# A change to a kernel

A Trainium2 kernel in raw Bass. Each change is traced through the code before it is run; then its result is given, and at the end why.

## The inputs

From the reference program:

~~~python
kernel_name = 'mk_adaln_ffn_d2_seqx_r4_35e4f6'
~~~

The reference program's inputs, by name, type and shape:

~~~text
x: float32 [8, 256, 1024]
itok_B_1_14: int32 [8]
itok_B_1_7: int32 [8]
L0_cond_weight: float32 [16, 1024, 1024]
L0_ffn_gamma: float32 [1024]
L0_ffn_beta: float32 [1024]
L0_ffn_w1: float32 [1024, 1024]
L0_ffn_b1: float32 [1024]
L0_ffn_w3: float32 [1024, 1024]
L0_ffn_b3: float32 [1024]
L1_cond_weight: float32 [1024, 1024]
L1_cond_bias: float32 [1024]
L1_cond_lora_a_weights: float32 [8, 16, 1024]
L1_cond_lora_b_weights: float32 [8, 1024, 16]
L1_cond_scaling_factors: float32 [8]
L1_ffn_W_res: float32 [16, 1024]
L1_ffn_W_pre: float32 [4, 1024]
L1_ffn_W_post: float32 [4, 1024]
L1_ffn_H_res_base: float32 [4, 4]
L1_ffn_H_pre_base: float32 [4]
L1_ffn_H_post_base: float32 [4]
L1_ffn_gate: float32 [1]
L1_ffn_W_branch: float32 [256, 256]
~~~

## The kernel

This version passes the check below. Parts that the changes do not touch are left out, as marked.

~~~python
from contextlib import ExitStack
import concourse.bass as bass
from concourse import mybir
F32 = mybir.dt.float32
F32R = mybir.dt.float32r
BF16 = mybir.dt.bfloat16
I32 = mybir.dt.int32
ALU = mybir.AluOpType
ACT = mybir.ActivationFunctionType
AX = mybir.AxisListType
P = 128
LN_EPS = 1e-5
# ... lines 13 to 18 left out
def adaln_ffn(nc, x_tok, x_tr, cond_w, ids_cond, ids_lora, gamma, beta, w1, b1, w3, b3, base_w, base_w_nat,
              lora_a, lora_bt, lora_b_nat, bias_row, bias_col, scaling, head_w, head_base, gate, branch_w, out):
    NB, _, NTOK, D = x_tok.shape
    KC = D // P
    PAIRS = KC // 2
    S = NTOK * P
# ... lines 25 to 36 left out
    HALF = NB // 2
# ... lines 38 to 44 left out
    def wait(eng, sem, n):
        if isinstance(n, int) and n <= 0:
            return
        eng.wait_ge(sem, n)
    with ExitStack() as ctx:
# ... lines 50 to 62 left out
        def sem(name):
            return ctx.enter_context(nc.semaphore(name))
        PS = ctx.enter_context(nc.psum_tensor("PS", [P, 8, H2], F32))
        T_BANK, O_BANK, LL_BANK, LG_BANK = 4, 6, 6, 7
# ... lines 67 to 69 left out
        xT_hi = sb("xT_hi", [P, KC, S], F32R)
        xT_lo = sb("xT_lo", [P, KC, S], F32R)
# ... lines 72 to 79 left out
        gate_c = sb("gate_c", [P, 4], F32)
# ... lines 81 to 87 left out
        vecs = sa("vecs", [P, 6, D], F32)
# ... lines 89 to 130 left out
        my = [sb(f"my{i}", [P, D], F32)[:, :] for i in range(MIX)]
        mr = [sb(f"mr{i}", [P, D], F32) for i in range(MIX)]
        dg = [sb(f"dg{i}", [P, NR, P], F32) for i in range(2)]
        rest.close()
        part_w.close()
        ny = [sb_in(ctx, f"ny{i}", [P, D], F32) for i in range(GROUP)]
        nr = [sb_in(ctx, f"nr{i}", [P, D], F32) for i in range(GROUP)]
        hflat = [h[:, :, :, :].rearrange("p t i j -> p (t i j)") for h in hres]
        vec_ld, ids_ld, ones_set = sem("vec_ld"), sem("ids_ld"), sem("ones_set")
        id_zero, id_set = sem("id_zero"), sem("id_set")
        misc_ld, wb_split, b_set, b_ld = sem("misc_ld"), sem("wb_split"), sem("b_set"), sem("b_ld")
        st_ld = [sem(f"st_ld{i}") for i in range(ST)]
        st_max, st_inv, st_q, st_T, st_ev = sem("st_max"), sem("st_inv"), sem("st_q"), sem("st_T"), sem("st_ev")
        swst, swld = sem("swst"), sem("swld")
        v_mm, v_sb, v_T, v_hi, v_lo = sem("v_mm"), sem("v_sb"), sem("v_T"), sem("v_hi"), sem("v_lo")
        c_mm, c_sb, c_st = sem("c_mm"), sem("c_sb"), sem("c_st")
        wld = [sem(f"wld{i}") for i in range(PAIRS)]
        whi_done, wlo_done, l0_pair, l0_evac = sem("whi_done"), sem("wlo_done"), sem("l0_pair"), sem("l0_evac")
        ln_step, ln_sqrt, q1_done, q2_done = sem("ln_step"), sem("ln_sqrt"), sem("q1_done"), sem("q2_done")
        t1_done, e1_done, m1_done, o1_done = sem("t1_done"), sem("e1_done"), sem("m1_done"), sem("o1_done")
        t3_done, e3_done, m3_done, o3_done = sem("t3_done"), sem("e3_done"), sem("m3_done"), sem("o3_done")
        g_pre, g_act, g_step = sem("g_pre"), sem("g_act"), sem("g_step")
        xr_ld, xb3_done, x1_done = sem("xr_ld"), sem("xb3_done"), sem("x1_done")
        x1_st = [sem(f"x1_st{t}") for t in range(NTOK)]
        x1n_ld = [sem(f"x1n_ld{t}") for t in range(NTOK)]
        xt_done, xh_done, xl_done = sem("xt_done"), sem("xh_done"), sem("xl_done")
        a_ld, a_hi, a_lo, e_ld, e_hi, e_lo = sem("a_ld"), sem("a_hi"), sem("a_lo"), sem("e_ld"), sem("e_hi"), sem("e_lo")
        ll_done, f_done, ls_done = sem("ll_done"), sem("f_done"), sem("ls_done")
        l1_done, lg_done, y_ev, ss_done = sem("l1_done"), sem("lg_done"), sem("y_ev"), sem("ss_done")
        hd_step, hd_sqrt, hd_exp, xp_step = sem("hd_step"), sem("hd_sqrt"), sem("hd_exp"), sem("xp_step")
        xpT_done, xph_done, xpl_done, br_done = sem("xpT_done"), sem("xph_done"), sem("xpl_done"), sem("br_done")
        xrb_ld, rr_done = sem("xrb_ld"), sem("rr_done")
        y_st = [sem(f"y_st{t}") for t in range(NTOK)]
        r_st = [sem(f"r_st{t}") for t in range(NTOK)]
        sk_step, sk_exp = sem("sk_step"), sem("sk_exp")
        k_step = [sem(f"k_step{i}") for i in range(2)]
        my_ld = [sem(f"my_ld{i}") for i in range(MIX)]
        o_st = [sem(f"o_st{i}") for i in range(MIX)]
        dg_done, pm_done, pm_ev, mx_acc = sem("dg_done"), sem("pm_done"), sem("pm_ev"), sem("mx_acc")
        n_ld = [sem(f"n_ld{i}") for i in range(GROUP)]
        n_st = sem("n_st")
        b_zero = sem("b_zero")
        gate_step, gate_exp = sem("gate_step"), sem("gate_exp")
# ... lines 174 to 184 left out
        def _(sp):
            sp.dma_start(ids[0:1, 0, :], ids_cond).then_inc(ids_ld, 16)
            sp.dma_start(ids[0:1, 1, :], ids_lora).then_inc(ids_ld, 16)
            def load_w(s, pr):
                a = sp.value_load(ids[0:1, 0, bass.ds(s, 1)], min_val=0, max_val=cond_w.shape[0] - 1)
                if s == HALF:
                    sp.wait_ge(wlo_done, pr + 1)
                else:
                    wait(sp, l0_pair, (s - 1) * PAIRS + pr + 1)
                src = cond_w[bass.ds(a, 1), :, 2 * pr:2 * pr + 2, :].rearrange("a p c n -> (a p) c n")
                sp.dma_start(w_raw[pr][:, :, :], src).then_inc(wld[pr], 16)
                xs = x_tr[s:s + 1, :, 2 * pr:2 * pr + 2, :].rearrange("a p c n -> (a p) c n")
                sp.dma_start(x_raw[pr][:, :, :], xs).then_inc(wld[pr], 16)
            def load_base(pr):
                sp.wait_ge(l0_pair, (HALF - 1) * PAIRS + pr + 1)
                sp.dma_start(w_raw[pr][:, :, :], base_w[:, 2 * pr:2 * pr + 2, :]).then_inc(wld[pr], 16)
# ... lines 201 to 213 left out
            def load_xres(s):
                wait(sp, x1_done, NTOK * s)
                sp.dma_start(xres[:, :, :], x_tok[bass.ds(s, 1), :, :, :].rearrange("a p t n -> (a p) t n")).then_inc(xr_ld, 16)
            def store_x1(s, t):
                sp.wait_ge(x1_done, NTOK * s + t + 1)
                sp.dma_start(x1_dram[bass.ds(NTOK * s + t, 1), :, :].rearrange("a p n -> (a p) n"),
                             x1buf[t][:, :]).then_inc(x1_st[t], 16)
            load_stage(0)
            load_stage(1)
            sp.wait_ge(ids_ld, 32)
# ... lines 224 to 250 left out
            load_w(2, 2)
# ... lines 252 to 254 left out
            load_w(2, 3)
            load_nat(6)
            load_nat(7)
            def step_a(s):
                load_w(s + 1, 0)
                load_w(s + 1, 1)
                store_x1(s - 2, 0)
                load_w(s + 1, 2)
                store_x1(s - 2, 1)
                load_w(s + 1, 3)
                load_xres(s - 1)
# ... lines 266 to 279 stand in the diff
                    step_a_base(s)
                else:
                    step_a(s)
            sp.wait_ge(c_sb, 2)
# ... lines 284 to 292 stand in the diff
                sp.dma_start(x1n[t][:, :], x1_dram[bass.ds(NTOK * b + t, 1), :, :].rearrange("a p n -> (a p) n")
                             ).then_inc(x1n_ld[t], 16)
            def load_lora(b):
                a = sp.value_load(ids[0:1, 1, bass.ds(b, 1)], min_val=0, max_val=NA - 1)
                wait(sp, a_lo, b)
                sp.dma_start(a_st[:, :, :], lora_a[bass.ds(a, 1), :, :, :].rearrange("a p c r -> (a p) c r")).then_inc(a_ld, 16)
                wait(sp, e_lo, b)
                for r in (0, 32, 64):
                    sp.dma_start(estage[r:r + RANK, 0:D], lora_bt[bass.ds(a, 1), :, :].rearrange("a r n -> (a r) n")).then_inc(e_ld, 16)
                    sp.dma_start(estage[r:r + RANK, D:D + NH], c_dram[bass.ds(a, 1), :, :].rearrange("a r n -> (a r) n")).then_inc(e_ld, 16)
                    sp.dma_start(e_scale[r:r + RANK, :], scaling[bass.ds(a, 1), :].to_broadcast([RANK, 1])).then_inc(e_ld, 16)
            def load_xr(b):
                for t in range(NTOK):
                    wait(sp, r_st[t], 16 * b)
# ... lines 307 to 318 left out
            def step_b(b, first=False, last=False):
                if not first:
                    store_y(b - 1)
                if not last:
                    for t in range(NTOK):
                        load_x1n(b + 1, t)
                    load_lora(b + 1)
# ... lines 326 to 332 stand in the diff
            store_x1(NB - 2, 1)
            load_xres(NB - 1)
            for t in range(NTOK):
                load_x1n(1, t)
            sp.wait_ge(b_set, 1)
            for r in (RANK, 32 + RANK, 64 + RANK):
                sp.dma_start(estage[r:r + 1, 0:D], bias_row).then_inc(b_ld, 16)
                sp.dma_start(estage[r:r + 1, D:D + NH], cb_dram).then_inc(b_ld, 16)
            sp.dma_start(wbst[:, :, :], branch_w).then_inc(b_ld, 16)
            load_lora(0)
            store_x1(NB - 1, 0)
            store_x1(NB - 1, 1)
# ... lines 345 to 359 left out
            sp.wait_ge(wlo_done, PAIRS)
            for j in range(MIX):
                load_mix(j)
            sp.wait_ge(l1_done, 4 * NB)
# ... lines 364 to 390 left out
        def _(pool):
            nc.gpsimd.memset(ident[:, :], 0.0).then_inc(id_zero, 1)
            pool.wait_ge(id_zero, 1)
            nc.gpsimd.affine_select(out=ident[:, :], in_=ident[:, :], compare_op=ALU.not_equal, fill=1.0,
                                    base=0, pattern=[[-1, P]], channel_multiplier=1).then_inc(id_set, 1)
            def split_lo(pr):
                pool.wait_ge(whi_done, pr + 1)
                nc.gpsimd.tensor_tensor(w_lo[pr][:, :, :], w_raw[pr][:, :, :], w_hi[pr][:, :, :],
                                        ALU.subtract).then_inc(wlo_done, 1)
            def add_b3(s):
                pool.wait_ge(xr_ld, 16 * (s + 1))
                for t in range(NTOK):
                    nc.gpsimd.tensor_tensor(xres[:, t, :], xres[:, t, :], vecs[:, V_B3, :], ALU.add).then_inc(xb3_done, 1)
            pool.wait_ge(vec_ld, 16 * 4)
            for s in range(HALF - 2):
                add_b3(s)
            split_lo(0)
            split_lo(1)
            add_b3(HALF - 2)
            split_lo(2)
            split_lo(3)
            for s in range(HALF - 1, NB):
                add_b3(s)
            def lora_lo(b):
                pool.wait_ge(a_hi, b + 1)
                nc.gpsimd.tensor_tensor(av_lo[:, :, 0:RANK], a_st[:, :, :], av_hi[:, :, 0:RANK],
                                        ALU.subtract).then_inc(a_lo, 1)
# ... lines 418 to 420 left out
        def _(act):
            def split_hi(pr):
                act.wait_ge(wld[pr], 32 * HALF + 16)
                nc.scalar.activation(w_hi[pr][:, :, :], w_raw[pr][:, :, :], ACT.Copy).then_inc(whi_done, 1)
# ... lines 425 to 431 left out
            def evac_l0(s, t):
                act.wait_ge(l0_pair, PAIRS * (s + 1))
                wait(act, t1_done, 4 * (s - 1) + 2 * t + 2)
                nc.scalar.activation(hbuf[t][:, :].rearrange("p (b n) -> p b n", b=2), PS[:, 2 * t:2 * t + 2, :],
                                     ACT.Copy).then_inc(l0_evac, 1)
# ... lines 437 to 440 left out
            def quant1(s, t):
                act.wait_ge(ln_step, LN_OPS * (NTOK * s + t + 1))
                nc.scalar.activation(hbuf[t][:, :], hbuf[t][:, :], ACT.Identity, bias=round_c[:, 0:1],
                                     scale=lnst[:, t, 9:10]).then_inc(q1_done, 1)
# ... lines 445 to 451 left out
            def evac_T(s, t, which):
                done, ev = (t1_done, e1_done) if which == 1 else (t3_done, e3_done)
                if which == 1:
                    wait(act, m3_done, 4 * (s - 1) + 2 * t + 2)
                else:
                    act.wait_ge(m1_done, 4 * s + 2 * t + 2)
                for h in range(2):
                    act.wait_ge(done, 4 * s + 2 * t + h + 1)
                    nc.scalar.activation(qT[t][:, 4 * h:4 * h + 4, :],
                                         PS[:, T_BANK + h, :].rearrange("p (c n) -> p c n", c=4),
                                         ACT.Identity, bias=round_c[:, 1:2]).then_inc(ev, 1)
            act.wait_ge(ones_set, 1)
            for m in range(KC):
                evac_stage(m)
                if m == 3:
                    for v, src in ((V_GAMMA, gamma), (V_BETA, beta)):
# ... lines 468 to 475 stand in the diff
                act.dma_start(vecs[:, v, :], src.to_broadcast([P, D])).then_inc(vec_ld, 16)
            ln_root(0, 0)
            evac_stage(KC)
            evac_stage(KC + 1)
            quant1(0, 0)
            evac_stage(KC + 2)
            evac_stage(KC + 3)
            ln_root(0, 1)
            evac_T(0, 0, 1)
            quant1(0, 1)
            evac_stage(KC + 4)
            evac_stage(KC + 5)
            evac_T(0, 1, 1)
            gelu(0, 0)
            quant2(0, 0)
            gelu(0, 1)
            quant2(0, 1)
            evac_l0(1, 0)
# ... lines 494 to 499 stand in the diff
            def composites_1():
                act.wait_ge(v_mm, KC)
                nc.scalar.activation(vsb[0:NH, :].rearrange("p (b n) -> p b n", b=2), PS[0:NH, O_BANK:O_BANK + 2, :],
                                     ACT.Copy).then_inc(v_sb, 1)
            def composites_2():
                act.wait_ge(c_mm, 2)
                nc.scalar.activation(csb[:, 0, :], PS[:, O_BANK, 0:NH], ACT.Copy).then_inc(c_sb, 1)
                nc.scalar.activation(csb[0:1, 1, :], PS[0:1, O_BANK, NH:2 * NH], ACT.Copy).then_inc(c_sb, 1)
                act.wait_ge(v_T, 1)
# ... lines 509 to 527 stand in the diff
                evac_T(s - 1, 1, 1)
                gelu(s - 1, 0)
                quant2(s - 1, 0)
                if s == HALF - 1:
# ... lines 532 to 549 stand in the diff
                nc.scalar.activation(av_hi[:, :, 0:RANK], a_st[:, :, :], ACT.Copy).then_inc(a_hi, 1)
            def stack_hi(b):
                act.wait_ge(e_ld, 16 * 9 * (b + 1))
                wait(act, l1_done, 4 * b)
                wait(act, lg_done, b)
                nc.scalar.activation(es[0:LZ, :], estage[:, :], ACT.Copy, scale=e_scale[:, 0:1]).then_inc(e_hi, 1)
            def evac_ll(b):
                act.wait_ge(ll_done, b + 1)
                nc.scalar.activation(fbuf[:, :], PS[:, LL_BANK, 0:S], ACT.Copy)
                nc.scalar.activation(ls[0:RANK, :], PS[0:RANK, LL_BANK, 0:S], ACT.Copy)
                nc.scalar.activation(ls[32:32 + RANK, :], PS[0:RANK, LL_BANK, 0:S], ACT.Copy).then_inc(f_done, 1)
            def evac_y(b, t):
                for h in range(2):
                    act.wait_ge(l1_done, 4 * b + 2 * t + h + 1)
                    wait(act, y_st[t], 16 * b)
                    nc.scalar.activation(y[t][:, h * H2:(h + 1) * H2], PS[:, 2 * t + h, :], ACT.Copy).then_inc(y_ev, 1)
# ... lines 566 to 571 left out
            def head_exp(b):
                act.wait_ge(hd_step, HD_OPS * b + 11)
                nc.scalar.activation(hp[:, :, :, :], sm[:, :, :, :], ACT.Exp).then_inc(hd_exp, 1)
            def evac_xp(b):
                act.wait_ge(xpT_done, b + 1)
# ... lines 577 to 588 stand in the diff
            evac_T(NB - 1, 1, 1)
            for t in range(NTOK):
                gelu(NB - 1, t)
                quant2(NB - 1, t)
            for t in range(NTOK):
                evac_T(NB - 1, t, 3)
            def step_b(b, first=False, last=False):
# ... lines 596 to 601 left out
                if not last:
                    lora_hi(b + 1)
                    evac_xT(b + 1, 0)
# ... lines 605 to 611 left out
            nc.scalar.activation(wb_hi[:, :, :], wbst[:, :, :], ACT.Copy).then_inc(wb_split, 1)
            lora_hi(0)
            def exponentials(g):
                act.wait_ge(sk_step, SK_OPS * g + 2)
                nc.scalar.activation(hres[g][:, :, :, :], skz[:, :, :, :], ACT.Exp, scale=INV_TAU).then_inc(sk_exp, 1)
# ... lines 617 to 619 left out
                nc.scalar.activation(hres[g][:, :, :, :], hres[g][:, :, :, :], ACT.Exp).then_inc(sk_exp, 1)
# ... lines 621 to 628 left out
            def diagonals(k):
                g, j = (0, k) if k < GROUP else (1, k - GROUP + BY_DVE)
                wait(act, pm_done, k - 1)
# ... lines 632 to 636 left out
            def evac_mix(k):
# ... lines 638 to 640 left out
                nc.scalar.activation(to[:, :].rearrange("p (b n) -> p b n", b=2), PS[:, b:b + 2, :], ACT.Copy).then_inc(pm_ev, 1)
# ... lines 642 to 656 left out
        def _(pe):
            pe.wait_ge(id_set, 1)
            def l0(s, pr):
                pe.wait_ge(wld[pr], 32 * s + 32 + (16 if s >= HALF else 0))
                if pr == 0:
                    wait(pe, l0_evac, NTOK * s)
                for c in range(2):
                    for t in range(NTOK):
                        for h in range(2):
                            mm = pe.matmul(PS[:, 2 * t + h, :], x_raw[pr][:, c, t * P:(t + 1) * P],
                                           w_raw[pr][:, c, h * H2:(h + 1) * H2],
                                           start=(pr == 0 and c == 0), stop=(pr == PAIRS - 1 and c == 1))
                mm.then_inc(l0_pair, 1)
            def stage_T(m):
                pe.wait_ge(st_q, m + 1)
                for h in range(2):
                    if m == KC + 4:
                        pe.wait_ge(e1_done, h + 1)
                    elif m == KC + 6:
                        pe.wait_ge(e1_done, 2 + h + 1)
                    else:
                        wait(pe, st_ev, 2 * (m - 1) + h + 1)
                    for c in range(4):
                        tr = pe.transpose(PS[:, T_BANK + h, c * P:(c + 1) * P],
                                          stage[m][:, (4 * h + c) * P:(4 * h + c + 1) * P], ident[:, :])
                    tr.then_inc(st_T, 1)
            def t_bank_free(s, t, which, h):
                if which == 1 and s == 0:
# ... lines 685 to 691 stand in the diff
                elif which == 1:
                    wait(pe, e3_done, 4 * (s - 1) + 2 + h + 1)
                else:
                    pe.wait_ge(e1_done, 4 * s + 2 + h + 1)
            def o_bank_free(s, t, which, h):
                if t == 1:
                    pe.wait_ge(o1_done if which == 1 else o3_done, 4 * s + h + 1)
                elif which == 1:
                    wait(pe, o3_done, 4 * (s - 1) + 2 + h + 1)
                else:
                    pe.wait_ge(o1_done, 4 * s + 2 + h + 1)
            def transposes(s, t, which):
                q, done, src = (q1_done, t1_done, hbuf) if which == 1 else (q2_done, t3_done, gbuf)
                pe.wait_ge(q, NTOK * s + t + 1)
                for h in range(2):
                    t_bank_free(s, t, which, h)
                    for c in range(4):
                        tr = pe.transpose(PS[:, T_BANK + h, c * P:(c + 1) * P],
                                          src[t][:, (4 * h + c) * P:(4 * h + c + 1) * P], ident[:, :])
                    tr.then_inc(done, 1)
            def product(s, t, which):
                ev, done, wq = (e1_done, m1_done, w1q) if which == 1 else (e3_done, m3_done, w3q)
                pe.wait_ge(ev, 4 * s + 2 * t + 2)
                for h in range(2):
                    o_bank_free(s, t, which, h)
                    for c in range(KC):
                        mm = pe.matmul(PS[:, O_BANK + h, :], qT[t][:, c, :], wq[:, c, h * H2:(h + 1) * H2],
                                       start=(c == 0), stop=(c == KC - 1))
                    mm.then_inc(done, 1)
# ... lines 721 to 740 left out
            def composites_1():
                pe.wait_ge(misc_ld, 5 * 16)
# ... lines 743 to 762 left out
            def step_a(s):
                transposes(s - 2, 0, 3)
                l0(s, 0)
                if s == 3:
                    composites_2()
                    l0(s, 1)
                    pe.wait_ge(c_sb, 2)
                    pe.wait_ge(v_lo, 1)
                product(s - 2, 0, 3)
                transposes(s - 2, 1, 3)
                if s != 3:
                    l0(s, 1)
                product(s - 2, 1, 3)
                transposes(s - 1, 0, 1)
                l0(s, 2)
# ... lines 778 to 793 stand in the diff
                        tr = pe.transpose(PS[:, T_BANK + h, c * P:(c + 1) * P],
                                          x1n[t][:, (4 * h + c) * P:(4 * h + c + 1) * P], ident[:, :])
                    tr.then_inc(xt_done, 1)
            def low_and_heads(b):
                pe.wait_ge(xl_done, 4 * b + 4)
                pe.wait_ge(a_lo, b + 1)
                if isinstance(b, int) and b == 0:
                    pe.wait_ge(o3_done, 4 * NB)
                elif not (isinstance(b, int) and b == 1):
                    pe.wait_ge(rr_done, b * NTOK - NTOK)
                for i, (a, xx) in enumerate(((av_hi, xT_hi), (av_lo, xT_hi), (av_hi, xT_lo))):
# ... lines 805 to 808 left out
            def base(b, t, h):
                if isinstance(b, int) and b == 0:
                    pe.wait_ge(l0_evac, NTOK * (NB - 1) + t + 1)
                else:
                    pe.wait_ge(y_ev, b * 4 + (2 * t + h - 3))
                pe.wait_ge(xl_done, 4 * b + 2 * t + 2)
                for c in range(KC):
                    for xx, ws in ((xT_hi, w_hi), (xT_hi, w_lo), (xT_lo, w_hi)):
                        pe.matmul(PS[:, 2 * t + h, :], xx[:, c, t * P:(t + 1) * P],
                                  ws[c // 2][:, c % 2, h * H2:(h + 1) * H2],
                                  start=(c == 0 and xx is xT_hi and ws is w_hi), stop=False)
            def low_rank(b, t, h):
                pe.wait_ge(ls_done, b + 1)
                pe.wait_ge(e_lo, b + 1)
                pe.matmul(PS[:, 2 * t + h, :], ls[:, t * P:(t + 1) * P], es[:, h * H2:(h + 1) * H2],
                          start=False, stop=True).then_inc(l1_done, 1)
            def heads(b):
                wait(pe, xpl_done, b)
# ... lines 827 to 848 left out
            def step_b(b, first=False, last=False):
                base(b, 0, 0)
# ... lines 851 to 853 left out
                base(b, 0, 1)
# ... lines 855 to 858 left out
                base(b, 1, 0)
                low_rank(b, 1, 0)
                heads(b)
                if not last:
                    x_transposes(b + 1, 0)
                base(b, 1, 1)
# ... lines 865 to 883 stand in the diff
                product(NB - 1, t, 3)
            low_and_heads(0)
            for t in range(NTOK):
                for h in range(2):
                    low_rank(0, t, h)
            heads(0)
            x_transposes(1, 0)
            x_transposes(1, 1)
# ... lines 892 to 921 left out
        def _(dve):
            nc.vector.memset(round_c[:, 0:1], ROUND)
            nc.vector.memset(round_c[:, 1:2], -ROUND).then_inc(ones_set, 1)
            nc.vector.memset(av_hi[:, :, :].bitcast(F32), 0.0)
            nc.vector.memset(av_lo[:, :, :].bitcast(F32), 0.0).then_inc(ones_set, 1)
            def quantise_stage(m):
                for u in (m, m + 1):
                    dve.wait_ge(st_ld[u], 16)
                    nc.vector.tensor_reduce(wsc[:, 0, u:u + 1], stage[u][:, :], AX.X, ALU.max,
                                            apply_absolute_value=True).then_inc(st_max, 1)
                for u in (m, m + 1):
                    dve.wait_ge(st_max, 2 * m + 1 + u - m)
                    nc.vector.tensor_scalar(wsc[:, 1, u:u + 1], wsc[:, 0, u:u + 1], 1.0 / QMAX, Q_FLOOR,
                                            ALU.mult, ALU.max).then_inc(st_max, 1)
                for u in (m, m + 1):
                    dve.wait_ge(st_max, 2 * m + 3 + u - m)
                    nc.vector.reciprocal(wsc[:, 2, u:u + 1], wsc[:, 1, u:u + 1]).then_inc(st_inv, 1)
                for u in (m, m + 1):
                    dve.wait_ge(st_inv, u + 1)
                    nc.vector.tensor_scalar(stage[u][:, :], stage[u][:, :], wsc[:, 2, u:u + 1], ROUND,
                                            ALU.mult, ALU.add).then_inc(st_q, 1)
            def layer_norm(s, t):
                k = LN_OPS * (NTOK * s + t)
                h = hbuf[t]
                dve.wait_ge(l0_evac, NTOK * s + t + 1)
                nc.vector.bn_stats(bnst[:, t, 0:6], h[:, 0:H2]).then_inc(ln_step, 1)
                nc.vector.bn_stats(bnst[:, t, 6:12], h[:, H2:D]).then_inc(ln_step, 1)
                dve.wait_ge(ln_step, k + 2)
                nc.vector.memset(lnst[:, t, 10:11], 0.0)
                nc.vector.bn_aggr(lnst[:, t, 0:2], bnst[:, t, :]).then_inc(ln_step, 1)
                dve.wait_ge(ln_step, k + 3)
                nc.vector.tensor_scalar(lnst[:, t, 2:3], lnst[:, t, 1:2], LN_EPS, None, ALU.add).then_inc(ln_step, 1)
                nc.vector.scalar_tensor_tensor(out=h[:, :], in0=h[:, :], scalar=lnst[:, t, 0:1], in1=vecs[:, V_GAMMA, :],
                                               op0=ALU.subtract, op1=ALU.mult).then_inc(ln_step, 1)
                dve.wait_ge(ln_sqrt, NTOK * s + t + 1)
                nc.vector.reciprocal(lnst[:, t, 4:5], lnst[:, t, 3:4]).then_inc(ln_step, 1)
                dve.wait_ge(ln_step, k + 6)
                nc.vector.tensor_scalar(lnst[:, t, 5:6], lnst[:, t, 4:5], lnst[:, t, 4:5], lnst[:, t, 2:3],
                                        ALU.mult, ALU.mult).then_inc(ln_step, 1)
                dve.wait_ge(ln_step, k + 7)
                nc.vector.tensor_scalar(lnst[:, t, 5:6], lnst[:, t, 5:6], -0.5, 1.5, ALU.mult, ALU.add).then_inc(ln_step, 1)
                dve.wait_ge(ln_step, k + 8)
                nc.vector.tensor_scalar(lnst[:, t, 6:7], lnst[:, t, 5:6], lnst[:, t, 4:5], None, ALU.mult).then_inc(ln_step, 1)
                dve.wait_ge(ln_step, k + 9)
                nc.vector.scalar_tensor_tensor(out=h[:, :], in0=h[:, :], scalar=lnst[:, t, 6:7], in1=vecs[:, V_BETA, :],
                                               op0=ALU.mult, op1=ALU.add).then_inc(ln_step, 1)
                dve.wait_ge(ln_step, k + 10)
                nc.vector.tensor_reduce(lnst[:, t, 7:8], h[:, :], AX.X, ALU.max, apply_absolute_value=True).then_inc(ln_step, 1)
                dve.wait_ge(ln_step, k + 11)
                nc.vector.tensor_scalar(lnst[:, t, 8:9], lnst[:, t, 7:8], 1.0 / QMAX, Q_FLOOR,
                                        ALU.mult, ALU.max).then_inc(ln_step, 1)
                dve.wait_ge(ln_step, k + 12)
                nc.vector.reciprocal(lnst[:, t, 9:10], lnst[:, t, 8:9]).then_inc(ln_step, 1)
            def finish_w1(s, t):
                j = NTOK * s + t
                g = gbuf[t]
                wait(dve, t3_done, 4 * (s - 1) + 2 * t + 2)
                for h in range(2):
                    dve.wait_ge(m1_done, 2 * j + h + 1)
                    nc.vector.scalar_tensor_tensor(out=g[:, h * H2:(h + 1) * H2], in0=PS[:, O_BANK + h, :],
                                                   scalar=lnst[:, t, 8:9], in1=vecs[:, V_SW1, h * H2:(h + 1) * H2],
                                                   op0=ALU.mult, op1=ALU.mult).then_inc(o1_done, 1)
                dve.wait_ge(o1_done, 2 * j + 2)
                nc.vector.tensor_tensor(g[:, :], g[:, :], vecs[:, V_B1, :], ALU.add).then_inc(g_pre, 1)
                dve.wait_ge(g_act, j + 1)
                nc.vector.tensor_reduce(q2st[:, t, 0:1], g[:, :], AX.X, ALU.max, apply_absolute_value=True).then_inc(g_step, 1)
                dve.wait_ge(g_step, G_OPS * j + 1)
                nc.vector.tensor_scalar(q2st[:, t, 1:2], q2st[:, t, 0:1], 1.0 / QMAX, Q_FLOOR,
                                        ALU.mult, ALU.max).then_inc(g_step, 1)
                dve.wait_ge(g_step, G_OPS * j + 2)
                nc.vector.reciprocal(q2st[:, t, 2:3], q2st[:, t, 1:2]).then_inc(g_step, 1)
            def finish_w3(s, t):
                j = NTOK * s + t
                wait(dve, x1_st[t], 16 * s)
                for h in range(2):
                    dve.wait_ge(m3_done, 2 * j + h + 1)
                    nc.vector.scalar_tensor_tensor(out=x1buf[t][:, h * H2:(h + 1) * H2], in0=PS[:, O_BANK + h, :],
                                                   scalar=q2st[:, t, 1:2], in1=vecs[:, V_SW3, h * H2:(h + 1) * H2],
                                                   op0=ALU.mult, op1=ALU.mult).then_inc(o3_done, 1)
                dve.wait_ge(o3_done, 2 * j + 2)
                dve.wait_ge(xb3_done, j + 1)
# ... lines 1003 to 1017 stand in the diff
            layer_norm(0, 0)
            quantise_stage(KC + 4)
            layer_norm(0, 1)
            quantise_stage(KC + 6)
            dve.wait_ge(vec_ld, 16 * 4)
# ... lines 1023 to 1032 stand in the diff
                    dve.wait_ge(swld, 32)
                if s == 3:
                    composites()
                finish_w3(s - 2, 0)
# ... lines 1037 to 1051 stand in the diff
                                               in1=es[32:64, :], op0=ALU.mult, op1=ALU.subtract).then_inc(e_lo, 1)
                dve.wait_ge(f_done, b + 1)
                nc.vector.tensor_tensor(ls[LO:LO + RANK, :], PS[0:RANK, LL_BANK, 0:S], ls[0:RANK, :],
                                        ALU.subtract).then_inc(ls_done, 1)
            def softmaxes(b):
# ... lines 1057 to 1063 left out
                nc.vector.tensor_scalar(hd[:, 1, :], hd[:, 0, :], 1.0 / D, RMS_EPS, ALU.mult, ALU.add).then_inc(hd_step, 1)
                n[0] += 1
                dve.wait_ge(hd_sqrt, b + 1)
                link(nc.vector.reciprocal(hd[:, 3, :], hd[:, 2, :]))
                link(nc.vector.tensor_tensor(hd[:, 4, :], hd[:, 3, :], hd[:, 3, :], ALU.mult))
# ... lines 1069 to 1072 left out
                for t in range(NTOK):
                    nc.vector.scalar_tensor_tensor(out=hz[:, t, :], in0=PS[:, LG_BANK, t * NH:(t + 1) * NH],
                                                   scalar=hd[:, 5, t:t + 1], in1=hbase[:, :],
                                                   op0=ALU.mult, op1=ALU.add).then_inc(hd_step, 1)
# ... lines 1077 to 1082 left out
                nc.vector.tensor_tensor(sm[:, :, :, :], hl, smr[:, 0, :].rearrange("p (t k i) -> p t k i", t=NTOK, i=1)
                                        .to_broadcast([P, NTOK, 2, NS]), ALU.subtract).then_inc(hd_step, 1)
# ... lines 1085 to 1092 left out
            def gather(b):
                wait(dve, xpT_done, b)
                for t in range(NTOK):
                    nc.vector.tensor_scalar(xp[t][:, :], y[t][:, 0:C], hp[:, t, 0, 0:1], None, ALU.mult).then_inc(xp_step, 1)
                for r in range(1, NS):
                    for t in range(NTOK):
                        dve.wait_ge(xp_step, 8 * b + 2 * r + t - 1)
                        nc.vector.scalar_tensor_tensor(out=xp[t][:, :], in0=y[t][:, r * C:(r + 1) * C],
                                                       scalar=hp[:, t, 0, r:r + 1], in1=xp[t][:, :],
                                                       op0=ALU.mult, op1=ALU.add).then_inc(xp_step, 1)
            def lo_xp(b):
                dve.wait_ge(xph_done, b + 1)
                nc.vector.tensor_tensor(xpT_lo[:, :, :, :], PS[:, LG_BANK, :].rearrange("p (t c n) -> p t c n", t=NTOK, c=2),
                                        xpT_hi[:, :, :, :], ALU.subtract).then_inc(xpl_done, 1)
            def distribute(b):
                dve.wait_ge(xrb_ld, 16 * NTOK * (b + 1))
                dve.wait_ge(br_done, b + 1)
                for t in range(NTOK):
                    for r in range(NS):
                        ins = nc.vector.scalar_tensor_tensor(out=xr[t][:, r * C:(r + 1) * C], in0=PS[:, LL_BANK, t * C:(t + 1) * C],
                                                             scalar=hp[:, t, 1, r:r + 1], in1=xr[t][:, r * C:(r + 1) * C],
                                                             op0=ALU.mult, op1=ALU.add)
# ... lines 1115 to 1124 stand in the diff
            dve.wait_ge(m1_done, 4 * NB)
            nc.vector.memset(estage[:, :], 0.0)
            nc.vector.memset(e_scale[:, :], 1.0)
            nc.vector.memset(es[:, :].bitcast(F32), 0.0)
# ... lines 1129 to 1135 left out
            nc.vector.tensor_tensor(wb_lo[:, :, :], wbst[:, :, :], wb_hi[:, :, :], ALU.subtract).then_inc(wb_split, 1)
            def rows(v, n):
                return v.rearrange("p t (i o) -> p t i o", o=1).to_broadcast([P, n, NS, NS])
            def cols(v, n):
                return v.rearrange("p t (o j) -> p t o j", o=1).to_broadcast([P, n, NS, NS])
# ... lines 1141 to 1144 left out
            def sinkhorn_start(g):
# ... lines 1146 to 1160 left out
                for i in range(2):
                    nc.vector.tensor_tensor(kmat[i][:, :, :, :], hr[:, chain[i], :, :], cols(ska[:, 1, chain[i], :], HG),
                                            ALU.mult).then_inc(k_step[i], 1)
# ... lines 1164 to 1253 left out
    I = {k: np.asarray(v) for k, v in inputs.items()}
# ... lines 1255 to 1298 left out
~~~

## The check

Each version is built for the chip and then run in the instruction-level simulator with its race detector on. The run must end, and the outputs must be finite and agree with the reference within bounds. A version can fail by a data race, a semaphore race, a deadlock, NaN or inf, wrong values, a read of memory that it has not written, or a refusal by the build. The simulator fills memory that was never written with NaN and refuses most reads of bytes that still belong to an earlier tile.

## Change 1, to the kernel above

~~~diff
--- before.py
+++ after.py
@@ -266,14 +266,14 @@
             def step_a_base(s):
                 load_base(0)
                 store_x1(s - 2, 0)
+                load_base(1)
                 load_w(s + 1, 0)
-                load_base(1)
                 store_x1(s - 2, 1)
-                load_w(s + 1, 1)
                 load_base(2)
                 load_xres(s - 1)
+                load_w(s + 1, 1)
+                load_base(3)
                 load_w(s + 1, 2)
-                load_base(3)
                 load_w(s + 1, 3)
             for s in range(2, NB - 1):
                 if s + 1 == HALF:
@@ -284,9 +284,6 @@
             sp.dma_start(c_dram.rearrange("a r n -> (a r) n"), csb[:, 0, :]).then_inc(c_st, 16)
             sp.dma_start(cb_dram, csb[0:1, 1, :]).then_inc(c_st, 16)
             sp.wait_ge(c_st, 32)
-            store_x1(NB - 3, 0)
-            store_x1(NB - 3, 1)
-            load_xres(NB - 2)
             def load_x1n(b, t):
                 sp.wait_ge(x1_st[t], b * 16 + 16)
                 wait(sp, xt_done, b * 4 + (2 * t - 2))
@@ -326,7 +323,10 @@
                 if not first:
                     store_r(b - 1)
                 load_xr(b)
-            sp.wait_ge(l0_pair, PAIRS * NB)
+            store_x1(NB - 3, 0)
+            store_x1(NB - 3, 1)
+            load_xres(NB - 2)
+            sp.wait_ge(l0_pair, PAIRS * NB - 1)
             for t in range(NTOK):
                 load_x1n(0, t)
             store_x1(NB - 2, 0)
@@ -468,8 +468,6 @@
                         act.dma_start(vecs[:, v, :], src.to_broadcast([P, D])).then_inc(vec_ld, 16)
                     act.dma_start(hbase[:, :], head_base.to_broadcast([P, NH])).then_inc(misc_ld, 16)
                     act.dma_start(gate_c[:, 0:1], gate.to_broadcast([P, 1])).then_inc(misc_ld, 16)
-            act.wait_ge(gate_step, 1)
-            nc.scalar.activation(gate_c[:, 2:3], gate_c[:, 1:2], ACT.Exp).then_inc(gate_exp, 1)
             evac_l0(0, 0)
             evac_l0(0, 1)
             for v, src in ((V_B1, b1), (V_B3, b3)):
@@ -494,6 +492,8 @@
             evac_l0(1, 1)
             evac_stage(KC + 6)
             evac_stage(KC + 7)
+            act.wait_ge(gate_step, 1)
+            nc.scalar.activation(gate_c[:, 2:3], gate_c[:, 1:2], ACT.Exp).then_inc(gate_exp, 1)
             act.dma_start(w24[:, :, :], head_w).then_inc(misc_ld, 16)
             act.dma_start(bcol[:, :], bias_col).then_inc(misc_ld, 16)
             act.dma_start(bnat[:, :], lora_b_nat).then_inc(misc_ld, 16)
@@ -509,19 +509,27 @@
                 act.wait_ge(ones_set, 2)
                 nc.scalar.activation(av_hi[:, :, VC:VC + NH], PS[:, O_BANK + 1, 0:KC * NH].rearrange("p (c n) -> p c n", c=KC),
                                      ACT.Copy).then_inc(v_hi, 1)
+            def evac_xT(b, t):
+                for h in range(2):
+                    act.wait_ge(xt_done, 4 * b + 2 * t + h + 1)
+                    wait(act, l1_done, 4 * (b - 1) + 2 * t + 2)
+                    nc.scalar.activation(xT_hi[:, 4 * h:4 * h + 4, t * P:(t + 1) * P],
+                                         PS[:, T_BANK + h, :].rearrange("p (c n) -> p c n", c=4), ACT.Copy).then_inc(xh_done, 1)
             def step_a(s):
                 if s == 3:
                     composites_1()
                 ln_root(s - 1, 0)
                 evac_T(s - 2, 0, 3)
+                if s == HALF:
+                    split_hi(2)
                 quant1(s - 1, 0)
                 if s == 3:
                     composites_2()
-                if s == HALF:
-                    split_hi(3)
                 ln_root(s - 1, 1)
                 evac_T(s - 2, 1, 3)
                 quant1(s - 1, 1)
+                if s == HALF:
+                    split_hi(3)
                 evac_T(s - 1, 0, 1)
                 if s == HALF - 1:
                     split_hi(0)
@@ -532,18 +540,13 @@
                     split_hi(1)
                 evac_l0(s, 0)
                 evac_l0(s, 1)
+                if s == NB - 1:
+                    evac_xT(0, 0)
+                    evac_xT(0, 1)
                 gelu(s - 1, 1)
                 quant2(s - 1, 1)
-                if s == HALF - 1:
-                    split_hi(2)
             for s in range(2, NB):
                 step_a(s)
-            def evac_xT(b, t):
-                for h in range(2):
-                    act.wait_ge(xt_done, 4 * b + 2 * t + h + 1)
-                    wait(act, l1_done, 4 * (b - 1) + 2 * t + 2)
-                    nc.scalar.activation(xT_hi[:, 4 * h:4 * h + 4, t * P:(t + 1) * P],
-                                         PS[:, T_BANK + h, :].rearrange("p (c n) -> p c n", c=4), ACT.Copy).then_inc(xh_done, 1)
             def lora_hi(b):
                 act.wait_ge(a_ld, 16 * (b + 1))
                 wait(act, ll_done, b)
@@ -577,12 +580,10 @@
                 wait(act, br_done, b)
                 nc.scalar.activation(xpT_hi[:, :, :, :], PS[:, LG_BANK, :].rearrange("p (t c n) -> p t c n", t=NTOK, c=2),
                                      ACT.Copy).then_inc(xph_done, 1)
+            evac_T(NB - 2, 0, 3)
             ln_root(NB - 1, 0)
-            evac_T(NB - 2, 0, 3)
+            quant1(NB - 1, 0)
             evac_T(NB - 2, 1, 3)
-            quant1(NB - 1, 0)
-            evac_xT(0, 0)
-            evac_xT(0, 1)
             evac_T(NB - 1, 0, 1)
             ln_root(NB - 1, 1)
             quant1(NB - 1, 1)
@@ -685,7 +686,7 @@
                     pe.wait_ge(st_ev, 2 * (KC + 3 + 2 * t) + h + 1)
                 elif which == 3 and s == 0 and t == 0:
                     pe.wait_ge(st_ev, 2 * (KC + 7) + h + 1)
-                elif which == 1 and s == NB - 1 and t == 0:
+                elif which == 3 and s == NB - 2 and t == 0:
                     pe.wait_ge(xl_done, 2 + h + 1)
                 elif t == 1:
                     pe.wait_ge(e1_done if which == 1 else e3_done, 4 * s + h + 1)
@@ -778,16 +779,19 @@
                 product(s - 1, 0, 1)
                 transposes(s - 1, 1, 1)
                 l0(s, 3)
+                if s == NB - 1:
+                    x_transposes(0, 0)
+                    x_transposes(0, 1)
                 product(s - 1, 1, 1)
                 if s == 2:
                     composites_1()
-            for s in range(2, NB):
-                step_a(s)
             def x_transposes(b, t):
                 pe.wait_ge(x1n_ld[t], 16 * (b + 1))
                 for h in range(2):
-                    if t == 0 and isinstance(b, int) and b < 2:
-                        pe.wait_ge(e3_done, 4 * (NB - 2 + b) + 2 + h + 1)
+                    if t == 0 and isinstance(b, int) and b == 0:
+                        pe.wait_ge(e1_done, 4 * (NB - 2) + 2 + h + 1)
+                    elif t == 0 and isinstance(b, int) and b == 1:
+                        pe.wait_ge(e3_done, 4 * (NB - 1) + 2 + h + 1)
                     else:
                         pe.wait_ge(xl_done, b * 4 + (2 * t + h - 1))
                     for c in range(4):
@@ -865,19 +869,20 @@
                 low_rank(b, 1, 1)
                 if not last:
                     x_transposes(b + 1, 1)
-            for t in range(NTOK):
-                transposes(NB - 2, t, 3)
-                product(NB - 2, t, 3)
-            x_transposes(0, 0)
-            x_transposes(0, 1)
+            for s in range(2, NB):
+                step_a(s)
             pe.wait_ge(wlo_done, PAIRS)
             base(0, 0, 0)
+            transposes(NB - 2, 0, 3)
+            product(NB - 2, 0, 3)
+            base(0, 0, 1)
+            transposes(NB - 2, 1, 3)
+            product(NB - 2, 1, 3)
             transposes(NB - 1, 0, 1)
             product(NB - 1, 0, 1)
-            base(0, 0, 1)
+            base(0, 1, 0)
             transposes(NB - 1, 1, 1)
             product(NB - 1, 1, 1)
-            base(0, 1, 0)
             base(0, 1, 1)
             for t in range(NTOK):
                 transposes(NB - 1, t, 3)
@@ -1003,15 +1008,6 @@
                 nc.vector.tensor_tensor(x1buf[t][:, :], x1buf[t][:, :], xres[:, t, :], ALU.add).then_inc(x1_done, 1)
             for m in range(0, KC, 2):
                 quantise_stage(m)
-            dve.wait_ge(misc_ld, 2 * 16)
-            nc.vector.tensor_scalar(gate_c[:, 1:2], gate_c[:, 0:1], -1.0, None, ALU.mult).then_inc(gate_step, 1)
-            dve.wait_ge(gate_exp, 1)
-            nc.vector.tensor_scalar(gate_c[:, 1:2], gate_c[:, 2:3], 1.0, None, ALU.add).then_inc(gate_step, 1)
-            dve.wait_ge(gate_step, 2)
-            nc.vector.reciprocal(gate_c[:, 2:3], gate_c[:, 1:2]).then_inc(gate_step, 1)
-            dve.wait_ge(gate_step, 3)
-            nc.vector.tensor_scalar(gate_c[:, 3:4], gate_c[:, 2:3], -1.0, 1.0, ALU.mult, ALU.add).then_inc(gate_step, 1)
-            dve.wait_ge(gate_step, 4)
             quantise_stage(KC)
             quantise_stage(KC + 2)
             dve.wait_ge(vec_ld, 16 * 2)
@@ -1023,10 +1019,25 @@
             dve.wait_ge(swld, 16)
             finish_w1(0, 0)
             finish_w1(0, 1)
+            dve.wait_ge(misc_ld, 2 * 16)
+            nc.vector.tensor_scalar(gate_c[:, 1:2], gate_c[:, 0:1], -1.0, None, ALU.mult).then_inc(gate_step, 1)
+            dve.wait_ge(gate_exp, 1)
+            nc.vector.tensor_scalar(gate_c[:, 1:2], gate_c[:, 2:3], 1.0, None, ALU.add).then_inc(gate_step, 1)
+            dve.wait_ge(gate_step, 2)
+            nc.vector.reciprocal(gate_c[:, 2:3], gate_c[:, 1:2]).then_inc(gate_step, 1)
+            dve.wait_ge(gate_step, 3)
+            nc.vector.tensor_scalar(gate_c[:, 3:4], gate_c[:, 2:3], -1.0, 1.0, ALU.mult, ALU.add).then_inc(gate_step, 1)
+            dve.wait_ge(gate_step, 4)
             def composites():
                 dve.wait_ge(v_hi, 1)
                 nc.vector.tensor_tensor(av_lo[:, :, VC:VC + NH], PS[:, O_BANK + 1, 0:KC * NH].rearrange("p (c n) -> p c n", c=KC),
                                         av_hi[:, :, VC:VC + NH], ALU.subtract).then_inc(v_lo, 1)
+            def lo_xT(b, t):
+                for h in range(2):
+                    dve.wait_ge(xh_done, 4 * b + 2 * t + h + 1)
+                    nc.vector.tensor_tensor(xT_lo[:, 4 * h:4 * h + 4, t * P:(t + 1) * P],
+                                            PS[:, T_BANK + h, :].rearrange("p (c n) -> p c n", c=4),
+                                            xT_hi[:, 4 * h:4 * h + 4, t * P:(t + 1) * P], ALU.subtract).then_inc(xl_done, 1)
             def step_a(s):
                 layer_norm(s - 1, 0)
                 if s == 2:
@@ -1037,15 +1048,12 @@
                 layer_norm(s - 1, 1)
                 finish_w3(s - 2, 1)
                 finish_w1(s - 1, 0)
+                if s == NB - 1:
+                    lo_xT(0, 0)
+                    lo_xT(0, 1)
                 finish_w1(s - 1, 1)
             for s in range(2, NB):
                 step_a(s)
-            def lo_xT(b, t):
-                for h in range(2):
-                    dve.wait_ge(xh_done, 4 * b + 2 * t + h + 1)
-                    nc.vector.tensor_tensor(xT_lo[:, 4 * h:4 * h + 4, t * P:(t + 1) * P],
-                                            PS[:, T_BANK + h, :].rearrange("p (c n) -> p c n", c=4),
-                                            xT_hi[:, 4 * h:4 * h + 4, t * P:(t + 1) * P], ALU.subtract).then_inc(xl_done, 1)
             def lo_stacks(b):
                 dve.wait_ge(e_hi, b + 1)
                 nc.vector.scalar_tensor_tensor(out=es[32:64, :], in0=estage[32:64, :], scalar=e_scale[32:64, 0:1],
@@ -1115,10 +1123,8 @@
                     ins.then_inc(rr_done, 1)
             layer_norm(NB - 1, 0)
             finish_w3(NB - 2, 0)
-            lo_xT(0, 0)
+            layer_norm(NB - 1, 1)
             finish_w3(NB - 2, 1)
-            lo_xT(0, 1)
-            layer_norm(NB - 1, 1)
             finish_w1(NB - 1, 0)
             finish_w1(NB - 1, 1)
             dve.wait_ge(l0_pair, PAIRS * NB)
~~~

### Trace

1. Hunks in order.
- SP `step_a_base`: reorders `load_base`, `load_w`, `store_x1`, `load_xres` (`w_raw`, `x_raw`, `wld`).
- SP: `store_x1(NB-3,*)` and `load_xres(NB-2)` move below the definitions; the `l0_pair` wait drops to `PAIRS * NB - 1` before `load_x1n(0,t)`.
- ACT: gate exponential moves after `evac_stage(KC + 7)`.
- ACT `step_a`: `split_hi(2)` and `split_hi(3)` move; `evac_xT(0,*)` enters step NB-1; `evac_T(NB-2,0,3)`, `ln_root`, `quant1` are reordered afterwards.
- PE: `t_bank_free` and `x_transposes` waits change (banks 4, 5); x transposes enter step NB-1; tail products interleave with `base(0,…)`.
- DVE: gate arithmetic moves after `finish_w1(0,1)`; `lo_xT(0,*)` enters step NB-1; the tail layer norms are reordered.

2. SP at s = HALF-1. `load_base(0)` needs only `l0(HALF-1,0)`. Can `load_w(HALF,0)`, waiting `wlo_done` 1, block something its own release needs? Release is `split_hi(0)` on ACT, then `split_lo(0)` on Pool. Pool first runs `add_b3` up to HALF-3, whose last load was issued in SP step HALF-2. ACT reaches `split_hi(0)` after `evac_T(HALF-2,0,1)`; PE gets there with weights of step HALF-1, loaded one step earlier. `load_base(1)` is already issued ahead, so `split_hi(1)` is served too.
`load_w(HALF,1)` wants `wlo_done` 2, given by that.
`load_w(HALF,2)` wants 3: Pool runs `add_b3(HALF-2)` first, needing `load_xres(HALF-2)`, which now stands earlier in the list, as does `load_base(2)`. No cycle so far.

3. `split_hi(2)` in ACT step HALF follows `evac_T(HALF-2,0,3)`, which needs PE `transposes(HALF-2,0,3)`, the first item of PE's step. It needs nothing from `load_w(HALF,2)`.
`split_hi(3)` follows `quant1(HALF-1,1)`, hence `layer_norm(HALF-1,1)`, which follows `finish_w3(HALF-2,0)`. That needs `x1_st[0]` ≥ 16*(HALF-2) (`store_x1(HALF-3,0)`, issued) and `xb3_done` from `add_b3(HALF-2)`, which precedes `split_lo(2)`.
PE must do `transposes(HALF-2,1,3)`, after `l0(HALF,0)`, and these need `wlo_done` 1 only. `load_base(3)` is issued before `load_w(HALF,2)` blocks. `l0(HALF,3)` comes later in PE. The half switch does not deadlock, and `wld` stays at 32*HALF+16 for each `split_hi`, because `load_w(HALF,pr)` waits for `wlo_done`.

4. Gate. Can `misc_ld` ≥ 32 be met by the wrong DMAs? `pe.wait_ge(misc_ld, 5 * 16)` matches five loads: `hbase`, gate, `w24`, `bcol`, `bnat`. The last three are issued by ACT after `act.wait_ge(gate_step, 1)`, and DVE sets that after passing the `misc_ld` wait. So only the first two can fill 32.
Deadlock? DVE waits `gate_exp`, given after `evac_stage(KC + 7)`. Before it, ACT needs `gelu(0,1)` and the last stage transposes; `finish_w1(0,1)` and `quantise_stage(KC + 6)` precede the gate on DVE. In the earlier order ACT ran `evac_stage(KC + 7)` before `ln_root(1,0)`, so PE's path there could not rest on `layer_norm(1,0)` completing, which DVE runs next. Each gate read has its wait: `gate_step` 2, 3, 4.

5. Step NB-1, entry into the T banks. PE runs `transposes(NB-2,1,1)`, `l0(NB-1,3)`, `x_transposes(0,0)`. The wait is `e1_done` ≥ 4*(NB-2)+2+h+1, the evacuation of (NB-2,1) half h, exactly the last reader of bank 4+h. ACT performs it before `evac_l0(NB-1,*)`, so it arrives.
`x_transposes(0,1)` waits `xl_done` ≥ 1+h, from `lo_xT(0,0)`; its ACT reader is ordered through `xh_done`.
`x1n_ld[0]` ≥ 16 needs SP past `store_x1(NB-3,1)`, which needs `finish_w3(NB-3,1)`; DVE does that before `finish_w1(NB-2,0)`. No cycle.

6. DVE in step NB-1: `finish_w1(NB-2,0)`, `lo_xT(0,0)`, `lo_xT(0,1)`, `finish_w1(NB-2,1)`. The first needs `gelu(NB-2,0)`, which ACT runs before `evac_xT`. `lo_xT(0,1)` needs `xh_done` 3 and 4, then PE `x_transposes(0,1)`, released by `lo_xT(0,0)`. PE then does `product(NB-2,1,1)`; ACT's `gelu(NB-2,1)` comes after `evac_xT(0,1)`. All four queues advance. At one moment ACT may read bank 5 while DVE reads bank 4: different banks, which the Trainium skill's PSUM page allows.

7. PE tail. `base(0,0,0)`: `l0_evac` ≥ 2*(NB-1)+1 covers the read of banks 0, 1; `xl_done` ≥ 2 covers token half 0.
`transposes(NB-2,0,3)` takes the new branch: `xl_done` ≥ 3+h, the last reader of bank 4+h, `lo_xT(0,1)`.
`product(NB-2,0,3)` waits `o1_done` for (NB-2,1).
`transposes(NB-1,0,1)` now falls to `e3_done` ≥ 4*(NB-2)+2+h+1, `evac_T(NB-2,1,3)`, the right preceding reader.
`base(0,1,0)` waits `l0_evac` 2*NB and `xl_done` 4.
`x_transposes(1,0)` waits `e3_done` 4*(NB-1)+2+h+1, numerically its former value.

8. Tail on ACT and DVE. ACT: `evac_T(NB-2,0,3)`, `ln_root`/`quant1(NB-1,0)`, `evac_T(NB-2,1,3)`, `evac_T(NB-1,0,1)`, `ln_root(NB-1,1)`. DVE: norm 0, `finish_w3(NB-2,0)`, norm 1, `finish_w3(NB-2,1)`. Could norm 1 starve? Its root follows `evac_T(NB-1,0,1)`, which needs `transposes(NB-1,0,1)`, after `product(NB-2,1,3)`, needing `o3_done` from `finish_w3(NB-2,0)` only. That is already done. `product(NB-1,0,1)` needs `finish_w3(NB-2,1)`, which follows norm 1, and norm 1 does not need that product. Closed. `qT[0]` reuse: `evac_T(NB-1,0,1)` waits `m3_done` 4*(NB-2)+2.

9. Names: PE's loop now follows `x_transposes` and `base`; `evac_xT` and `lo_xT` are defined before their `step_a`. `store_x1` and `load_xres` are unaffected by moving past definitions. `load_x1n(1,t)` still waits `xt_done` 2 and 4, so the transposes of step 0 have read the tiles.

10. `PAIRS * NB - 1`: `l0(NB-1,2)` is done, and `l0(NB-1,3)` may still read `x_raw[3]` and `w_raw[3]`. Is `x1n` laid over those? Its allocation is in left-out lines. If over pair 3, the load races; if over pairs 0 to 2, the wait is exact, since matmuls complete in program order. The printed lines show no overlap. `xT_hi` is written only after the x transposes, which follow every `l0`, so it is not newly exposed to those operands.

11. Every traced wait has a reachable producer, and each T-bank handover names its last reader. The riskiest new access is `x_transposes(0,0)` into banks 4 and 5, closed by the `e1_done` wait on 4*(NB-2)+2+h+1. The remaining doubt is a data race through the weaker `l0_pair` wait, resting on unseen placement. The forecast is a pass.

Verdict before the run: it passes the check (chance of passing: 75 in 100).

### Result

The version failed with a semaphore race.

~~~text
SemaphoreRace: Activation (I-1108) increments semaphore 100:vec_ld from 32 to 48 and is not ordered after DVE (I-4631)'s wait for it >= 32, which can be met by Activation (I-1084) (incremented it to 16), Activation (I-1085) (incremented it to 32) and also by Activation (I-1085) (incremented it to 32) and this update: on hardware the wait may pass after either.
~~~

## Trying a fix

The message says that Activation's third `vec_ld` increment, 32 to 48, can help meet DVE's wait for 32. Activation raises `vec_ld` to 16 and 32 with the gamma and beta loads, then to 48 and 64 with the `V_B1` and `V_B3` loads. DVE waits `vec_ld` 32 before `layer_norm(0, 0)`. Formerly `act.wait_ge(gate_step, 1)` stood between the pairs, behind DVE's `misc_ld` wait on two DMAs queued after gamma and beta; that chain likely supplied the missing order. Moving the gate wait behind `evac_stage(KC + 7)` removed it, and `evac_l0(0, *)` depends on no vector load. A repair can order the third load after the first two increments. A `vec_ld` wait on Activation before the loop supplies that and leaves the gate moved. The printed `misc_ld` loads still follow the `gate_step` wait.

~~~diff
--- before.py
+++ after.py
@@ -471,4 +471,5 @@
             evac_l0(0, 0)
             evac_l0(0, 1)
+            act.wait_ge(vec_ld, 16 * 2)
             for v, src in ((V_B1, b1), (V_B3, b3)):
                 act.dma_start(vecs[:, v, :], src.to_broadcast([P, D])).then_inc(vec_ld, 16)
~~~

Activation passes the new wait only once both gamma and beta have landed, so the increments to 48 and 64 follow everything that DVE's wait for 32 counts. Both loads are issued earlier on Activation and wait for nothing later, so no deadlock arises. The remaining risk is a fault hidden behind this early one: the weaker `l0_pair` wait, whose safety rests on unprinted tile placement, or the reordered tail. That keeps the chance moderately high. Chance of passing: 82 in 100.

The patched version passed the check.

The run confirms that ordering the bias loads behind both vector loads removes the race; the patched version was not run on a chip. It cures the fault and keeps the whole change. It gives up having the bias loads in flight beside gamma and beta. "The printed `misc_ld` loads" is too wide: only `w24`, `bcol` and `bnat` follow the `gate_step` wait; `hbase` and the gate precede it.

## Why change 1 failed

By the rule for a wait on a count, an uncounted increment that could help fill it in place of a counted one is safe only when ordered after the wait or after the counted increments. The Trainium skill's DMA page explains what protected the kernel before the change: an engine's increment lands after its earlier writes, so `misc_ld` at 32 from the `hbase` and gate loads, issued after gamma and beta, meant that both of those had counted in full before `gate_step` let the bias loads go. It also shows the harm on a chip: eight engines with three increments and eight with one make 32, with beta unfinished.

The trace in hindsight. Step 4 went wrong. It asked whether `misc_ld` could be filled by the wrong DMAs and whether the gate could deadlock, and checked the new place of `act.wait_ge(gate_step, 1)`. It never asked what that wait had ordered in its old place, directly ahead of `evac_l0(0, 0)` and the loop issuing b1 and b3. The printed partial wait `dve.wait_ge(vec_ld, 16 * 2)`, beside four loads that raise `vec_ld`, was the sign to look for.

Step 11's "Every traced wait has a reachable producer" tested for deadlock; it did not test which increments can meet a wait. The doubt in step 10, the wait `PAIRS * NB - 1`, is not the reported fault, and the patched version passed with that wait kept.

To carry over. When a wait is moved past DMA issues, check each semaphore those DMAs raise: if another engine waits for a partial count on it, the moved wait may have been what kept later loads from filling that count.
